# A change to a kernel

A Trainium2 kernel in raw Bass. Each change is traced through the code before it is run; then its result is given, and at the end why.

## The inputs

From the reference program:

~~~python
kernel_name = 'mk_macaron_d1_jaxref_r4_fd6251'
_drawn_inputs = setup_inputs
def setup_inputs(seed: int=0):
    np.random.seed(seed)
    _w = jnp.asarray
    def _L0_attn_setup():
        import jax, jax.numpy as jnp
        import numpy as np
        D_MODEL = 512
        N_HEADS = 16
        SEQ_LEN = 512
        BATCH = 2
        BIAS_MAX = 8.0
        def alibi_bias(n_heads, seq_len, dtype):
            pos = jnp.arange(1 - seq_len, 1, dtype=dtype)
            m = jnp.arange(1, n_heads + 1, dtype=dtype) * (BIAS_MAX / n_heads)
            slopes = 1.0 / 2.0 ** m
            return pos[None, :] * slopes[:, None]
        key = jax.random.key(seed)
        k1, k2, k3 = jax.random.split(key, 3)
        s = 1.0 / np.sqrt(D_MODEL)
        x = jax.random.normal(k1, (BATCH, SEQ_LEN, D_MODEL), dtype=jnp.float32)
        Wqkv = jax.random.normal(k2, (3 * D_MODEL, D_MODEL), dtype=jnp.float32) * s
        b_qkv = jnp.zeros((3 * D_MODEL,), dtype=jnp.float32)
        Wout = jax.random.normal(k3, (D_MODEL, D_MODEL), dtype=jnp.float32) * s
        b_out = jnp.zeros((D_MODEL,), dtype=jnp.float32)
        return {'x': x, 'Wqkv': Wqkv, 'b_qkv': b_qkv, 'Wout': Wout, 'b_out': b_out}
    _L0_attn_in = _L0_attn_setup()
    def _L0_ffn_setup():
        import jax, jax.numpy as jnp
        import numpy as np
        B, S, H, I, E, K = (4, 1024, 512, 256, 32, 4)
        key = jax.random.key(seed)
        k1, k2, k3, k4, k5, k6 = jax.random.split(key, 6)
        hidden_states = jax.random.normal(k1, (B, S, H), dtype=jnp.float32)
        topk_idx = jax.random.randint(k2, (B * S, K), 0, E)
        w = jax.random.uniform(k3, (B * S, K), dtype=jnp.float32)
        topk_weight = w / jnp.sum(w, axis=-1, keepdims=True)
        scale = 0.02
        gate_weight = jax.random.normal(k4, (E, I, H), dtype=jnp.float32) * scale
        up_weight = jax.random.normal(k5, (E, I, H), dtype=jnp.float32) * scale
        down_weight = jax.random.normal(k6, (E, H, I), dtype=jnp.float32) * scale
        return {'hidden_states': hidden_states, 'gate_weight': gate_weight, 'up_weight': up_weight, 'down_weight': down_weight, 'topk_idx': topk_idx, 'topk_weight': topk_weight}
    _L0_ffn_in = _L0_ffn_setup()
    _d = {'L0_attn_x': _L0_attn_in['x'], 'L0_attn_Wqkv': _L0_attn_in['Wqkv'], 'L0_attn_b_qkv': _L0_attn_in['b_qkv'], 'L0_attn_Wout': _L0_attn_in['Wout'], 'L0_attn_b_out': _L0_attn_in['b_out'], 'L0_ffn_gate_weight': _L0_ffn_in['gate_weight'], 'L0_ffn_up_weight': _L0_ffn_in['up_weight'], 'L0_ffn_down_weight': _L0_ffn_in['down_weight'], 'L0_ffn_topk_idx': _L0_ffn_in['topk_idx'], 'L0_ffn_topk_weight': _L0_ffn_in['topk_weight']}
    _x0 = _d['L0_attn_x']
    _d['L0_attn_x'] = jax.random.normal(jax.random.fold_in(jax.random.key(seed), 1), (8, 512, 512), dtype=_x0.dtype)
    del _x0
    return _d
def setup_inputs(seed=0):
    import zlib
    import numpy as np
    out = dict(_drawn_inputs(seed))
    spreads = {'L0_attn_b_qkv': (0.0, 0.1), 'L0_attn_b_out': (0.0, 0.1)}
    factors = {'L0_ffn_gate_weight': 3.013,
     'L0_ffn_up_weight': 2.941,
     'L0_ffn_down_weight': 2.949,
     'L0_ffn_topk_weight': 6.257}
    for name, (base, spread) in spreads.items():
        noise = np.random.default_rng([zlib.crc32(name.encode()), seed]).standard_normal(out[name].shape)
        drawn = base * np.exp(spread * noise) if base else spread * noise
        out[name] = jnp.asarray(drawn.astype(out[name].dtype))
    for name, factor in factors.items():
        out[name] = (out[name] * factor).astype(out[name].dtype)
    return out
~~~

## The kernel

This version passes the check below. Parts that the changes do not touch are left out, as marked.

~~~python
from contextlib import ExitStack
import concourse.bass as bass
from concourse import mybir
P = 128
ALU = mybir.AluOpType
ACT = mybir.ActivationFunctionType
AX = mybir.AxisListType
F32 = mybir.dt.float32
F32R = mybir.dt.float32r
BF16 = mybir.dt.bfloat16
I32 = mybir.dt.int32
T, D, E, K, I = 4096, 512, 32, 4, 256
B, S, H, HD = 8, 512, 16, 32
# ... lines 14 to 17 left out
DC = D // P
# ... lines 19 to 21 left out
NS = 4
SLOT0 = 4
EPS = 1e-5
NEG = -1e30
# ... lines 26 to 33 left out
C_ID, C_MQ, C_MK, C_ONE, C_KEEP = 0, P, 2 * P, 3 * P, 4 * P
C_TRI, C_ROW, C_COL, C_END = C_KEEP, C_KEEP + P, C_KEEP + P + 256, C_KEEP + P + 257
# ... lines 36 to 48 left out
def moments(v, spare, st, k):
    v.sem_inc(spare, 1)
    return v.bn_aggr(st[:, k, 6:8], st[:, k, 0:6])
def inverse_deviation(g, spare, done, turn, st, rstd):
    g.sem_inc(spare, 1)
    g.tensor_scalar(rstd[:, 0, :], st[:, :, 7], EPS, None, ALU.add).then_inc(done, 1)
    g.wait_ge(done, turn * 2 + 1)
    g.tensor_tensor(rstd[:, 0, :], rstd[:, 0, :], rstd[:, 1, :], ALU.pow).then_inc(done, 1)
def route(nc, tb, const_d, idx_d, wk_d, x_d, x1_d, xn_d):
    with ExitStack() as c:
        sb = lambda name, shape, dt=F32: c.enter_context(nc.sbuf_tensor(f"r_{name}", shape, dt))
        sem = lambda name: c.enter_context(nc.semaphore(f"r_{name}"))
# ... lines 61 to 71 left out
        prev, ends, nblk, first, last, off = (small[:, n, :] for n in range(6))
# ... lines 73 to 83 left out
        ps_pair = c.enter_context(nc.psum_tensor("r_ps_pair", [P, 2, NB], F32))
        s_in, s_v, s_cnt, s_pre = sem("in"), sem("v"), sem("cnt"), sem("pre")
        s_pos, s_eq, s_valp, s_valc = sem("pos"), sem("eq"), sem("valp"), sem("valc")
        s_mm, s_ln, s_spare, s_spare_g = sem("mm"), sem("ln"), tb["spare"]["v"], tb["spare"]["g"]
# ... lines 88 to 91 left out
        cst, cst_r = tb["cst"], sb("cst", [P, C_END - C_KEEP])
        def routing(column, n):
            return cst_r[:, ds(column - C_KEEP, n)]
        def row(n):
            return routing(C_ROW, n)
        with nc.Block() as block:
            @block.sync
            def _(sp):
                sp.dma_start(cst[:, :], const_d[:, 0:C_KEEP]).then_inc(s_in, 16)
                sp.dma_start(cst_r[:, :], const_d[:, C_KEEP:C_END]).then_inc(s_in, 16)
                sp.dma_start(idx[:, :], idx_d).then_inc(s_in, 16)
                for k in range(4):
                    sp.dma_start(xt[:, k, :], x_d[k * P:(k + 1) * P, :]).then_inc(s_x[k], 16)
                    sp.sem_inc(s_o[k], 16)
# ... lines 106 to 117 left out
            def _(v):
# ... lines 119 to 144 left out
                v.tensor_tensor(weq[:, :, :], tidxf[:, :].unsqueeze(2).to_broadcast([P, NT * K, E]),
                                row(E).unsqueeze(1).to_broadcast([P, NT * K, E]), ALU.is_equal).then_inc(s_weq, 1)
# ... lines 147 to 166 left out
                def chunk(q, h):
# ... lines 168 to 171 left out
                    v.tensor_tensor(eqc[:, h, :, :],
                                    posf[:, 1, ds(q * CH, CH)].unsqueeze(2).to_broadcast([P, CH, NB]),
                                    row(NB).unsqueeze(1).to_broadcast([P, CH, NB]),
# ... lines 175 to 192 left out
                ch.step(v.tensor_scalar(pair[:, 0, :], ps_pair[:, 1, :], float(J), -1.0, ALU.mult, ALU.add))
                ch.step(v.tensor_scalar(pair[:, 1, :], ps_pair[:, 0, :], 0.0, float(FAR), ALU.is_equal, ALU.mult))
                ch.step(v.tensor_tensor(pair[:, 0, :], pair[:, 0, :], ps_pair[:, 0, :], ALU.add))
                ch.step(v.tensor_tensor(pair[:, 0, :], pair[:, 0, :], pair[:, 1, :], ALU.add))
# ... lines 197 to 200 left out
                for h in range(2):
                    ch.step(v.tensor_scalar(trash[:, h:h + 1], routing(C_COL, 1), float(T + h * P), None, ALU.add))
                    ch.step(v.tensor_scalar(ends_of[:, :, h], ends_of[:, :, h], trash[:, h:h + 1], None, ALU.min))
                ch.step(v.tensor_copy(tb["tok"][:, :], pair[:, 0, :]))
                ch.step(v.tensor_tensor(ended[:, :, :], last[0:1, :].unsqueeze(1).to_broadcast([1, NB + 2, E]),
                                        cst_r[0:1, C_ROW - C_KEEP:C_ROW - C_KEEP + NB + 2].unsqueeze(2).to_broadcast([1, NB + 2, E]),
                                        ALU.is_le))
                ch.step(v.tensor_reduce(bt[:, 0, :], ended[:, :, :], AX.X, ALU.add))
# ... lines 209 to 212 left out
                ch.step(v.tensor_tensor_scan(bt[:, 2, :], bt[:, 1, :], bt[:, 1, :], 2.0, ALU.add, ALU.max))
                ch.step(v.tensor_scalar(bt[:, 4, :], cst_r[0:1, C_ROW - C_KEEP:C_ROW - C_KEEP + NB + 2],
                                        float(OB - 1), None, ALU.add))
# ... lines 216 to 218 left out
                ch.step(v.tensor_tensor(bt[:, 4, :], bt[:, 4, :], bt[:, 1, :], ALU.add))
                ch.step(v.tensor_scalar(bt[:, 4, :], bt[:, 4, :], -1.0, 16.0, ALU.add, ALU.mult))
# ... lines 221 to 225 left out
                ch.step(v.tensor_tensor(bt[:, 3, :], bt[:, 3, :], bt[:, 2, :], ALU.add))
                ch.step(v.tensor_scalar(bt[:, 3, :], bt[:, 3, :], float(WROW), float(SLOT0), ALU.mult, ALU.add))
# ... lines 228 to 250 left out
            def _(g):
# ... lines 252 to 259 left out
                ch.step(g.tensor_tensor(wd[:, :, :], part[:, :, 0, :], part[:, :, 1, :], ALU.add))
                ch.step(g.tensor_tensor(wd[:, :, :], wd[:, :, :], part[:, :, 2, :], ALU.add))
                ch.step(g.tensor_tensor(wd[:, :, :], wd[:, :, :], part[:, :, 3, :], ALU.add))
# ... lines 263 to 273 left out
            def _(pe):
                pe.sem_inc(s_mm, 2)
                pe.wait_ge(s_cnt, 1)
                pe.matmul(ps_cnt[:, 0, :], routing(C_TRI, P), cnt[:, :], start=True, stop=True)
                pe.matmul(ps_cnt[:, 1, :], cst[:, C_ONE:C_ONE + P], cnt[:, :], start=True,
                          stop=True).then_inc(s_pre, 1)
                def place(q, h, first, last):
                    pe.wait_ge(s_valp, q + 1)
                    pe.wait_ge(s_valc, q + 1)
                    for j in range(CH):
                        mm = pe.matmul(ps_pair[:, :, :].rearrange("p a n -> p (a n)"), eqp[:, h, j, :],
                                       val[:, h, j, :, :].rearrange("p a n -> p (a n)"),
                                       start=(first and j == 0), stop=(last and j == CH - 1),
                                       skip_group_check=True)
                    mm.then_inc(s_mm, 1)
# ... lines 289 to 295 left out
def moe(nc, tb, name, w_d, xn_d, x_d):
    with ExitStack() as c:
        sb = lambda n, shape, dt=F32: c.enter_context(nc.sbuf_tensor(f"{name}_{n}", shape, dt))
        ps = lambda n: c.enter_context(nc.psum_tensor(f"{name}_{n}", [P, 2, 512], F32))
        sem = lambda n: c.enter_context(nc.semaphore(f"{name}_{n}"))
# ... lines 301 to 304 left out
        xh, xl = sb("xh", [P, 2, DC, P], F32R), sb("xl", [P, 2, DC, P], F32R)
# ... lines 306 to 316 left out
        s_spare_a, s_spare_v, s_spare_s = (tb["spare"][e] for e in "avs")
# ... lines 318 to 322 left out
        ident = tb["cst"][:, C_ID:C_ID + P]
# ... lines 324 to 339 left out
        with nc.Block() as block:
            @block.sync
            def _(sp):
# ... lines 343 to 347 left out
                def load(b, r, h):
# ... lines 349 to 355 left out
                    with sp.Else():
                        sp.sem_inc(s_raw[h][r], 16)
# ... lines 358 to 364 left out
                def go(b, r):
# ... lines 366 to 368 left out
                    else:
                        want = sp.value_load(blk[0:1, 3, ds(b, 1)], min_val=0, max_val=16 * (NB // OB))
                        sp.wait_ge(s_sca[(r + OB - 1) % OB], want)
                        sp.sem_inc(s_spare_s, 1)
                    if not below(b, 2):
                        sp.wait_ge(s_sca[(r + OB - 2) % OB], landed(b - 2, (r + OB - 2) % OB))
                    sp.sem_inc(s_go, 1)
# ... lines 376 to 391 left out
            def _(g):
# ... lines 393 to 395 left out
                def gather(b, n, fetched):
                    g.wait_ge(s_it, fetched)
                    if not below(b, XB):
                        g.sem_inc(s_spare, 1)
                        g.wait_ge(s_xh, b - (XB - 1))
                    g.sem_inc(s_spare, 1)
                    g.indirect_dma_start(xg[:, n % XB, :], None, xn_d, bass.IndirectOffsetOnAxis(it[:, n:n + 1], 0),
                                         bounds_check=tok_max, oob_is_err=False).then_inc(s_gat[n % XB], 16)
                def scatter(b, n):
                    g.wait_ge(s_ob, b + 1)
                    g.sem_inc(s_spare, 1)
                    g.wait_ge(s_go, b + 1)
                    g.sem_inc(s_spare, 1)
                    g.indirect_dma_start(x_d, bass.IndirectOffsetOnAxis(it[:, n:n + 1], 0), ob[:, n % OB, :], None,
                                         compute_op=ALU.add).then_inc(s_sca[n % OB], 16)
# ... lines 411 to 433 left out
            def _(pe):
                def turn_x(b, j, r):
                    pe.wait_ge(s_gat[r], rounds(b, r) + 16)
                    if not below(b, 2):
                        pe.wait_ge(s_xl, b - 1)
                    for k in range(DC):
                        mm = pe.transpose(psx[:, j, k * P:(k + 1) * P], xg[:, r, k * P:(k + 1) * P], ident)
                    mm.then_inc(s_xt, 1)
                def gate_up(b, j, r, chunks):
                    at = pe.snap(slot[r], min_val=0, max_val=TOP)
# ... lines 444 to 450 left out
                    for k in chunks:
                        cols = ds(at + k * 2 * I, 2 * I)
                        for n, (x, w) in enumerate(((xh, wh), (xh, wl), (xl, wh))):
                            mm = pe.matmul(psg[:, j, :], x[:, j, k, :], w[:, cols],
                                           start=(k == 0 and n == 0), stop=(k == DC - 1 and n == 2))
                    if chunks[-1] == DC - 1:
                        mm.then_inc(s_gu, 1)
                def down(b, j, r):
                    at = pe.snap(slot[r], min_val=0, max_val=TOP)
# ... lines 460 to 463 left out
                    for k in range(IC):
                        cols = ds(at + (GU + k * D), D)
                        for n, (h, w) in enumerate(((hh, wh), (hh, wl), (hl, wh))):
                            mm = pe.matmul(pso[:, j, :], h[:, j, k, :], w[:, cols],
                                           start=(k == 0 and n == 0), stop=(k == IC - 1 and n == 2))
                    mm.then_inc(s_dn, 1)
                def turn_h(b, j):
# ... lines 471 to 473 left out
                    for k in range(IC):
                        mm = pe.transpose(psh[:, j, k * P:(k + 1) * P], hm[:, j, k * P:(k + 1) * P], ident)
                    mm.then_inc(s_ht, 1)
                slot = [pe.alloc_register(f"{name}_slot{r}") for r in range(NS)]
                def find_slot(b, r):
                    pe.reg_load(slot[r], blk[0:1, 2, ds(b, 1)])
                def turn(b, r):
# ... lines 481 to 484 left out
                    if there(b + 1):
                        turn_x(b + 1, 1 - j, (r + 1) % XB)
# ... lines 487 to 490 left out
                turn_x(0, 0, 0)
# ... lines 492 to 496 left out
            def _(a):
# ... lines 498 to 500 left out
                def weights_high(b, r, q):
                    at = a.snap(new[r], min_val=0, max_val=TOP)
                    if q in (0, 2):
                        a.wait_ge(s_raw[q // 2][r], (b - r) * (16 // NS) + 16)
                        a.sem_inc(s_spare_a, 1)
                        if q == 0 and not below(b, NS):
                            a.wait_ge(s_dn, b - (NS - 1))
                            a.sem_inc(s_spare_a, 1)
# ... lines 509 to 514 left out
                def rows_high(b, j, r):
                    e = a.snap(expert, min_val=0, max_val=E - 1)
                    a.wait_ge(s_xt, b + 1)
                    if not below(b, 2):
                        a.wait_ge(s_gu, b - 1)
                    a.activation(wcol[:, r:r + 1], xg[:, r, ds(e + D, 1)], ACT.Copy)
                    a.activation(xh[:, j, :, :], psx[:, j, :].rearrange("p (k n) -> p k n", k=DC),
                                 ACT.Copy).then_inc(s_xh, 1)
# ... lines 523 to 530 left out
                def result(b, j, r):
                    a.wait_ge(s_dn, b + 1)
                    if not below(b, OB):
                        a.sem_inc(s_spare_a, 1)
# ... lines 535 to 543 left out
                def turn(b, r):
# ... lines 545 to 547 left out
                    if there(b + 1):
                        rows_high(b + 1, 1 - j, (r + 1) % XB)
# ... lines 550 to 565 left out
                for b in range(3):
# ... lines 567 to 569 left out
                    if b == 0:
                        find_expert(0)
                        rows_high(0, 0, 0)
# ... lines 573 to 577 left out
            def _(v):
# ... lines 579 to 581 left out
                def weights_low(b, r, q):
                    at = v.snap(new[r], min_val=0, max_val=TOP)
                    v.wait_ge(s_wh[q], b + 1)
                    v.sem_inc(s_spare_v, 1)
# ... lines 586 to 597 left out
                def rows_low(b, j):
                    v.wait_ge(s_xh, b + 1)
                    v.tensor_tensor(xl[:, j, :, :], psx[:, j, :].rearrange("p (k n) -> p k n", k=DC),
# ... lines 601 to 632 left out
                        rows_low(0, 0)
                blocks(v, turn)
                product_low(NB - 1, 1)
def attend(nc, tb, d):
    NG, HG, TB = H // 4, 4, S // P
    CQ = 3 * D
# ... lines 639 to 645 stand in the diff
        for g in range(NG):
            if not (last and g >= 2):
                found += [("q", g), ("k", g)]
            if g == 1 and not last:
                found += [("x", t) for t in range(TB)]
            if g == 3 and not last:
                found += [("v", t) for t in range(TB)]
            if not (last and g == 3):
# ... lines 654 to 662 left out
    class Bank:
# ... lines 664 to 668 left out
        def number(self, name, i):
            return self.base + self.order.index((name, i))
        def bank(self, name, i):
            return (self.order.index((name, i)) + (0 if self.first else N0)) % 2
# ... lines 673 to 680 left out
        def freed(self, name, i):
            return self.reads(self.order.index((name, i)) - 1)
        def read(self, name, i):
            return self.reads(self.order.index((name, i)) + 1)
    with ExitStack() as c:
        sb = lambda n, shape, dt=F32: c.enter_context(nc.sbuf_tensor(f"a_{n}", shape, dt))
        ps = lambda n, shape: c.enter_context(nc.psum_tensor(f"a_{n}", shape, F32))
        sem = lambda n: c.enter_context(nc.semaphore(f"a_{n}"))
        cst = tb["cst"]
        ident = cst[:, C_ID:C_ID + P]
# ... lines 691 to 697 stand in the diff
        bias_r, brow = biases[0:H, :, :], biases[32:34, :, :]
        xt = sb("xt", [P, TB, D])
        xn = sb("xn", [P, RX, D])
        free = sb("free", [P, 1])
        xth, xtl = sb("xth", [P, DC, S], F32R), sb("xtl", [P, DC, S], F32R)
        vt = sb("vt", [P, TB, D])
        mx = sb("mx", [P, 2, HG * TB])
        small = sb("small", [34, P], F32R)
        ones2 = small[32:34, :]
        mh, ml = biases[64:64 + HG * TB, 0, 0:P], small[0:HG * TB, :]
        pt = [sb("pt0", [P, HG, S]), sb("pt1", [P, HG, S - P])]
        ct = sb("ct", [P, S])
        cth, ctl = sb("cth", [P, DC, S], F32R), sb("ctl", [P, DC, S], F32R)
        x2 = sb("x2", [P, TB, D])
        st, rstd = sb("st", [P, 2, 4, 8]), sb("rstd", [P, 2, 2, 4])
        s_spare_v, s_spare_g, s_spare_s = (tb["spare"][e] for e in "vgs")
        with ExitStack() as c1:
            bias, ones_r = xt[0:H, 0, :], qk3[0:H, 0, 0, :]
            rows, rows_l, ones = xt[32:33, 1:3, :], xth[32:33, 0:2, :], xt[32:34, 0, 0:P]
            sem1 = lambda n: c1.enter_context(nc.semaphore(f"a_{n}"))
            s_wh, s_wl, s_rows, s_in, s_c, s_bh, s_bl = (sem1(n) for n in ("wh", "wl", "rows", "in", "c", "bh", "bl"))
            s_ld = [sem1(f"ld{r}") for r in range(RY)]
            pieces = [(k, n) for n in range(4) for k in range(DC)]
            half = lambda w, k, n: wqkv[w][:, k, n * D:(n + 1) * D] if n < 3 else wout[w][:, k, :]
            with nc.Block() as block:
                @block.sync
                def _(sp):
                    for i, (k, n) in enumerate(pieces):
# ... lines 726 to 729 left out
                    sp.wait_ge(s_c, 2)
                    for row in (0, 1):
                        for st_, at in ((stq, 3 * HD), (stk, 3 * HD + 2)):
                            sp.dma_start(raw(st_[at + row:at + row + 1, :, :]),
                                         raw(qk3[0:2 * HG, 0, 0, :])).then_inc(s_rows, 16)
# ... lines 735 to 738 left out
                def _(a):
# ... lines 740 to 742 left out
                    for i, (k, n) in enumerate(pieces):
# ... lines 744 to 747 left out
                    a.activation(bqk[:, 0:DC], bqk[:, 0:DC], ACT.Copy, scale=SCALE)
                    a.activation(biases[32:33, :, :], rows, ACT.Copy).then_inc(s_bh, 1)
                @block.vector
                def _(v):
                    for i, (k, n) in enumerate(pieces):
# ... lines 753 to 759 left out
                def _(g):
                    g.memset(ones, 1.0)
                    g.memset(bias_r[:, 1, :].bitcast(F32), 1.0).then_inc(s_c, 1)
                    g.wait_ge(s_c, 1)
                    g.tensor_copy(ones2, ones)
                    g.tensor_copy(ones_r, bias_r[:, 1, :].bitcast(F32)).then_inc(s_c, 1)
                    g.wait_ge(s_c, 2)
                    g.wait_ge(s_in, 48)
# ... lines 768 to 774 stand in the diff
        s_xin = sem("xin")
        s_st, s_mom, s_rd, s_xn = sem("st"), sem("mom"), sem("rd"), sem("xn")
        s_w, s_wfa, s_wfd = sem("w"), sem("wfa"), sem("wfd")
        s_xh, s_qc, s_qh, s_stk = sem("xh"), sem("qc"), sem("qh"), sem("stk")
        s_a, s_am, s_mh, s_mr = sem("a"), sem("am"), sem("mh"), sem("mr")
        s_b, s_e, s_pv = sem("b"), sem("e"), sem("pv")
# ... lines 781 to 786 left out
        with nc.Block() as block:
            @block.sync
            def _(sp):
                def load_x(b):
                    if not (whole(b) and b == 0):
                        sp.wait_ge(s_xn, b * TB)
                    sp.sem_inc(s_spare_s, 1)
                    sp.dma_start(xt[:, :, :], d["x1"][ds(b * S, S), :].rearrange("(t p) n -> p t n", p=P)
                                 ).then_inc(s_xin, 16)
                def stacks(u, g4):
                    slot = (g4 % 2) * HG
# ... lines 798 to 800 left out
                    for j in range(HG):
                        rows = slice(j * HD, (j + 1) * HD)
                        for n, to in enumerate((stq, stk)):
                            sp.dma_start(raw(to[0:3 * HD, slot + j, :]), raw(qk3[rows, n, :, :])).then_inc(s_stk, 16)
                    for r in range(2):
                        sp.dma_start(raw(stk[3 * HD + r:3 * HD + r + 1, slot:slot + HG, :]),
                                     raw(bias_r[g4 * HG:(g4 + 1) * HG, r, :])).then_inc(s_stk, 16)
                def residual(b):
                    if not (whole(b) and b == 0):
                        sp.wait_ge(s_x2o, b * 16)
                        sp.sem_inc(s_spare_s, 1)
                        sp.wait_ge(s_n2, b * TB + 1)
                        sp.sem_inc(s_spare_s, 1)
                    sp.dma_start(x2[:, :, :], d["x1"][ds(b * S, S), :].rearrange("(t p) n -> p t n", p=P)
                                 ).then_inc(s_xr, 16)
                def batch(b):
                    last = whole(b)
                    for g in range(NG):
                        if g == 0 and not last:
                            load_x(b + 1)
                        if not (last and g >= 2):
                            stacks(b * NG + (g + 2), (g + 2) % NG)
# ... lines 823 to 831 left out
            def _(g):
# ... lines 833 to 835 left out
                def split_context(b, g4):
                    u = b * NG + g4
                    g.wait_ge(s_ct, u + 1)
                    g.sem_inc(s_spare_g, 1)
                    g.wait_ge(s_w, b * NU + N0)
                    g.sem_inc(s_spare_g, 1)
                    g.tensor_copy(cth[:, g4, :], ct[:, :]).then_inc(s_cc, 1)
                    g.wait_ge(s_cc, u + 1)
                    g.tensor_tensor(ctl[:, g4, :], ct[:, :], cth[:, g4, :].bitcast(F32),
                                    ALU.subtract).then_inc(s_ch, 1)
                def outputs(b):
                    at = ds(b * S, S)
                    inverse(b, 1, s_mom2, s_rd2)
                    g.wait_ge(s_x2, b + 1)
                    g.sem_inc(s_spare_g, 1)
                    g.dma_start(d["x2"][at, :].rearrange("(t p) n -> p t n", p=P), x2[:, :, :]).then_inc(s_x2o, 16)
                    for t in range(TB):
                        g.wait_ge(s_n2, b * TB + (t + 2))
                        g.sem_inc(s_spare_g, 1)
                        g.dma_start(d["xn"][ds(b * S + t * P, P), 0:D], xn[:, t % RX, :]).then_inc(s_n2o[t % RX], 16)
# ... lines 856 to 864 stand in the diff
                    batch(b)
                batch(B - 1)
                g.wait_ge(s_x2o, 16 * B)
                for r in range(RX):
                    g.wait_ge(s_n2o[r], stored(B, r))
            @block.tensor
            def _(pe):
                def take(bk, name, i):
                    acts, vecs = bk.freed(name, i)
                    for s, n in ((s_wfa, acts), (s_wfd, vecs)):
                        if not (bk.first and n == 0):
                            pe.wait_ge(s, n)
                    return psw[:, bk.bank(name, i), :]
                def product(out, lhs, rhs, chunks, begun=False):
                    for k in chunks:
                        for n, (p, q) in enumerate(((0, 0), (0, 1), (1, 0))):
                            mm = pe.matmul(out, lhs[p](k), rhs[q](k), start=(k == 0 and n == 0 and not begun),
                                           stop=(k == DC - 1 and n == 2))
                    return mm
                def biased(out, which, lhs, rhs):
                    pe.matmul(out, ones2, brow[:, which, :], start=True, stop=False)
                    return product(out, lhs, rhs, range(DC), begun=True)
                def turn_x(bk, nb, t):
                    out = take(bk, "x", t)
                    pe.wait_ge(s_xn, nb * TB + (t + 1))
                    for k in range(DC):
                        mm = pe.transpose(out[:, k * P:(k + 1) * P], xn[:, t % RX, k * P:(k + 1) * P], ident)
                    mm.then_inc(s_w, 1)
                def project(out, g4, n, chunks):
                    cols = slice(n * D + g4 * P, n * D + (g4 + 1) * P)
                    return product(out, [lambda k, w=w: w[:, k, cols] for w in wqkv],
                                   [lambda k, x=x: x[:, k, :] for x in (xth, xtl)], chunks)
                def scores_row(u, slot, j, *tiles):
                    h = slot * HG + j
                    for t in tiles:
                        n = j * TB + t
                        if not (below(u, 1) and n < 2):
# ... lines 902 to 910 stand in the diff
                    pe.transpose(out[0:HG * TB, 0:P], mx[:, slot, :], ident).then_inc(s_w, 1)
                def values(bk, tiles):
                    for t in tiles:
                        out = take(bk, "v", t)
                        biased(out, 0, [lambda k, x=x: x[:, k, t * P:(t + 1) * P] for x in (xth, xtl)],
                               [lambda k, w=w: w[:, k, 2 * D:3 * D] for w in wqkv]).then_inc(s_w, 1)
                def output(bk, b):
                    pe.wait_ge(s_ch, b * NG + NG)
                    for t in range(TB):
                        out = take(bk, "o", t)
                        biased(out, 1, [lambda k, x=x: x[:, k, t * P:(t + 1) * P] for x in (cth, ctl)],
                               [lambda k, w=w: w[:, k, :] for w in wout]).then_inc(s_w, 1)
                def context(u, g, kt, part):
                    if part == 0:
                        pe.wait_ge(s_e, u * 16 + (kt * HG + HG + 1))
                        if kt == 0 and not below(u, 1):
                            pe.wait_ge(s_ct, u)
                    for j in range(HG):
                        at = (g * HG + j) * HD
                        mm = pe.matmul((psc, pss)[part][j * HD:(j + 1) * HD, kt * P:S],
                                       cst[:, C_ONE:C_ONE + HD] if part else vt[:, kt, at:at + HD],
                                       pt[kt % 2][:, j, 0:S - kt * P], start=(kt == 0), stop=(kt == TB - 1),
# ... lines 933 to 939 stand in the diff
                        pe.wait_ge(s_wfa, b * TB + TB)
                    for kt in range(TB):
# ... lines 942 to 990 stand in the diff
                pe.sem_inc(s_pv, 1)
                for t in range(TB):
                    turn_x(bk, 0, t)
                pe.wait_ge(s_wfd, TB)
                for g in range(2):
                    for n, name in enumerate("qk"):
                        project(take(bk, name, g), g, n, range(DC)).then_inc(s_w, 1)
                pe.wait_ge(s_stk, STK)
                for j in range(HG):
                    scores_row(0, 0, j, *range(TB))
                turn_maxima(bk, 0, 0, 0)
                values(bk, range(TB))
# ... lines 1003 to 1006 left out
            def _(a):
                def high(bk, u, i, g4, n):
                    name = "qk"[n]
                    a.wait_ge(s_w, bk.number(name, i) + 1)
                    if not below(u, 1):
                        a.wait_ge(s_stk, u * STK)
# ... lines 1013 to 1020 stand in the diff
                                     ACT.Copy).then_inc(s_xh, 1)
                def values(bk):
                    for t in range(TB):
                        a.wait_ge(s_w, bk.number("v", t) + 1)
                        a.activation(vt[:, t, :], psw[:, bk.bank("v", t), :], ACT.Copy).then_inc(s_wfa, 1)
                def probabilities(u, kt):
                    for j in range(HG):
                        n = kt * HG + j
                        a.wait_ge(s_b, u * 16 + (n + 1))
                        if j == 0:
                            a.wait_ge(s_pv, u * 4 + kt)
                        a.activation(pt[kt % 2][:, j, 0:S - kt * P], psb[:, n % 2, 0:S - kt * P],
                                     ACT.Exp).then_inc(s_e, 1)
                def maxima(u, slot):
                    a.wait_ge(s_mh, u * 2 + 2)
                    for r, m in enumerate((mh, ml)):
                        at = 3 * HD + 2 + r
                        a.dma_start(raw(stq[at:at + 1, slot * HG:(slot + 1) * HG, :].rearrange(
                            "a h (t q) -> a (h t) q", q=P)), raw(m)).then_inc(s_mr, 16)
                def batch(b):
                    last, bk = whole(b), Bank(b)
                    for g in range(NG):
                        u = b * NG + g
                        for kt in range(TB):
# ... lines 1045 to 1059 stand in the diff
                maxima(0, 0)
                values(bk)
                with a.Fori(0, B - 1) as b:
                    batch(b)
                batch(B - 1)
            @block.vector
            def _(v):
                def means(b):
                    v.wait_ge(s_xin, b * 16 + 16)
                    for t in range(TB):
                        ins = v.bn_stats(st[:, 0, t, 0:6], xt[:, t, :])
                    ins.then_inc(s_st, 1)
                    v.wait_ge(s_st, b + 1)
                    for t in range(TB):
                        ins = moments(v, s_spare_v, st[:, 0, :, :], t)
                    ins.then_inc(s_mom, 1)
# ... lines 1076 to 1078 left out
                def row(bk, b, t):
                    if t == 0:
                        v.wait_ge(s_rd, b * 2 + 2)
                    if t >= RX:
                        v.wait_ge(s_w, bk.number("x", t - RX) + 1)
                    elif not bk.first:
                        v.wait_ge(s_n2o[t], stored(b - 1, t))
                    normed(xn[:, t % RX, :], xt[:, t, :], 0, t).then_inc(s_xn, 1)
                def row_low(bk, b, t):
                    v.wait_ge(s_xh, b * TB + (t + 1))
                    at = slice(t * P, (t + 1) * P)
                    v.tensor_tensor(xtl[:, :, at], psw[:, bk.bank("x", t), :].rearrange("p (k n) -> p k n", k=DC),
                                    xth[:, :, at].bitcast(F32), ALU.subtract).then_inc(s_wfd, 1)
                def low(bk, u, i, g4, n):
                    v.wait_ge(s_qc, u * 2 + (n + 1))
                    v.scalar_tensor_tensor(qk3[:, n, 2 - n, :], psw[:, bk.bank("qk"[n], i), :],
                                           bqk[:, n * DC + g4:n * DC + g4 + 1], qk3[:, n, 0, :].bitcast(F32),
                                           ALU.add, ALU.subtract).then_inc(s_wfd, 1)
                    if n:
                        v.memset(free[:, :], 0.0).then_inc(s_qh, 1)
                def maxima(u, slot, j):
# ... lines 1100 to 1107 stand in the diff
                    if not below(u, 1):
                        v.wait_ge(s_mr, u * 32)
                    v.tensor_scalar(mh, src, -1.0, None, ALU.mult).then_inc(s_mh, 1)
                    v.wait_ge(s_mh, u * 2 + 1)
                    v.scalar_tensor_tensor(ml, src, -1.0, mh.bitcast(F32), ALU.mult,
                                           ALU.subtract).then_inc(s_mh, 1)
                    v.wait_ge(s_mh, u * 2 + 2)
                    v.memset(free[:, :], 0.0).then_inc(s_wfd, 1)
                def normalise(u):
                    v.wait_ge(s_pv, u * 4 + 5)
                    if not below(u, 1):
                        v.wait_ge(s_ch, u)
                    v.reciprocal(ct[:, :], pss[:, :]).then_inc(s_rs, 1)
                    v.wait_ge(s_rs, u + 1)
                    v.tensor_tensor(ct[:, :], psc[:, :], ct[:, :], ALU.mult).then_inc(s_ct, 1)
                def output(bk, b):
                    v.wait_ge(s_xr, b * 16 + 16)
                    for t in range(TB + 1):
                        if t < TB:
                            v.wait_ge(s_w, bk.number("o", t) + 1)
                            v.tensor_tensor(x2[:, t, :], psw[:, bk.bank("o", t), :], x2[:, t, :],
                                            ALU.add).then_inc(s_wfd, 1)
                        if t:
                            v.wait_ge(s_wfd, bk.read("o", t - 1)[1])
# ... lines 1132 to 1134 left out
                    for t in range(TB):
                        ins = moments(v, s_spare_v, st[:, 1, :, :], t)
# ... lines 1137 to 1140 left out
                            v.wait_ge(s_n2o[t % RX], stored(b, t % RX) + 16)
                        elif whole(b):
                            v.wait_ge(s_n2o[t], stored(b, t))
                        normed(xn[:, t % RX, :], x2[:, t, :], 1, t).then_inc(s_n2, 1)
                def batch(b):
                    last, bk = whole(b), Bank(b)
                    for g in range(NG):
# ... lines 1148 to 1171 stand in the diff
                    output(bk, b)
                bk = Bank(None)
                v.sem_inc(s_n2, 1)
                means(0)
                for t in range(TB + 2):
                    if t >= 2:
                        row_low(bk, 0, t - 2)
                    if t < TB:
                        row(bk, 0, t)
                for u in range(2):
                    for n in range(2):
                        low(bk, u, u, u, n)
                for j in range(HG):
                    maxima(0, 0, j)
# ... lines 1186 to 1198 left out
def macaron(nc, x, idx, wk, w, wqkv, bqk, bvo, wout, const, bias, out):
    with ExitStack() as c:
        sb = lambda n, shape, dt=F32: c.enter_context(nc.sbuf_tensor(n, shape, dt))
        tb = {"cst": sb("cst", [P, C_KEEP]),
              "tok": sb("tok", [P, NB], I32),
              "blk": sb("blk", [1, 4, NB + 2], I32)}
        tb["spare"] = {e: c.enter_context(nc.semaphore(f"spare_{e}")) for e in "vags"}
# ... lines 1206 to 1214 left out
def constants():
    import numpy as np
    c, r = np.zeros((P, C_END), np.float32), np.arange(P)
    c[:, C_ID:C_ID + P] = np.eye(P)
    c[:, C_MQ:C_MQ + P] = np.where(r[None, :] > r[:, None], NEG, 0.0)
    c[:, C_MK:C_MK + P] = np.where(r[:, None] > r[None, :], NEG, 0.0)
# ... lines 1221 to 1225 left out
def alibi():
# ... lines 1227 to 1229 left out
    return (np.arange(1 - S, 1, dtype=np.float32)[None, :] * slopes[:, None]).astype(np.float32)
def kernel(L0_attn_x, L0_attn_Wqkv, L0_attn_b_qkv, L0_attn_Wout, L0_attn_b_out, L0_ffn_gate_weight,
# ... lines 1232 to 1237 left out
    gu = np.concatenate([turned(L0_ffn_gate_weight, DC), turned(L0_ffn_up_weight, DC)], -1)
    gu = gu.transpose(0, 2, 1, 3).reshape(E, P, GU)
    dn = turned(L0_ffn_down_weight, IC).transpose(0, 2, 1, 3).reshape(E, P, IC * D)
    chunked = lambda a: np.asarray(a).T.reshape(DC, P, -1).transpose(1, 0, 2)
    b_qkv = np.asarray(L0_attn_b_qkv)
    arrays = {
# ... lines 1244 to 1248 left out
        "bqk_in": put(b_qkv[:2 * D].reshape(2 * DC, P).T),
# ... lines 1250 to 1260 left out
    return r.results[0]["out"].reshape(B, S, D)
~~~

## The check

Each version is built for the chip and then run in the instruction-level simulator with its race detector on. The run must end, and the outputs must be finite and agree with the reference within bounds. A version can fail by a data race, a semaphore race, a deadlock, NaN or inf, wrong values, a read of memory that it has not written, or a refusal by the build. The simulator fills memory that was never written with NaN and refuses most reads of bytes that still belong to an earlier tile. The race detector takes semaphore waits and drains, with what follows from them, as order. Queue order serves between TensorE's matmuls and transposes, except in the row-tile case below; on another engine it does not order a compute instruction's write after an earlier compute instruction's read, whatever the distance. It also counts as data races, when nothing orders them, two engines on one PSUM bank and 32-partition quadrant, reads included; two matmuls from different row tiles of one tiling mode into one bank and quadrant; and two Pool instructions in which different Q7 cores both read or both write the same 16 partitions, the cores being counted from each operand's start partition. A wait on an engine's compute instruction covers its earlier compute instructions. Most reads of SBUF or PSUM bytes last written under another tensor's name are refused, padding included.

## Change 1, to the kernel above

~~~diff
--- before.py
+++ after.py
@@ -639,7 +639,7 @@
     STK = 16 * (2 * HG + 2)
     SCALE = float(HD) ** -0.5
     RX = TB
-    A_AT = [range(8, 16), range(6, 16), range(4, 16), range(4, 16)]
+    X_AT = {8: 0, 10: 1, 14: 2}
     RY = TB
     def uses(last):
         found = []
@@ -691,7 +691,7 @@
         wqkv = [sb(f"wqkv_{n}", [P, DC, CQ], F32R) for n in "hl"]
         wout = [sb(f"wout_{n}", [P, DC, D], F32R) for n in "hl"]
         bqk = sb("bqk", [P, 2 * DC])
-        masks = sb("masks", [P, 3, P], BF16)
+        masks, causal = sb("masks", [P, 2, P], BF16), cst[:, C_MQ:C_MK + P].bitcast(BF16)
         stq, stk = sb("stq", [KROWS, 2 * HG, S], F32R), sb("stk", [KROWS, 2 * HG, S], F32R)
         qk3 = sb("qk3", [P, 2, 3, S], F32R)
         biases = sb("biases", [64 + HG * TB, 2, S], F32R)
@@ -768,7 +768,12 @@
                     g.tensor_copy(bias_r[:, 0, :], bias).then_inc(s_c, 1)
                     g.wait_ge(s_c, 3)
                     g.tensor_tensor(bias_r[:, 1, :], bias, bias_r[:, 0, :].bitcast(F32), ALU.subtract)
-                    g.tensor_copy(masks[:, :, :], cst[:, C_ID:C_ID + 3 * P].rearrange("p (m n) -> p m n", m=3))
+                    g.tensor_copy(masks[:, 0, :], ident)
+                    g.tensor_copy(masks[:, 1, :], cst[:, C_MK:C_MK + P]).then_inc(s_c, 1)
+                    g.wait_ge(s_c, 4)
+                    g.tensor_copy(causal[:, S - P:S], cst[:, C_MQ:C_MQ + P]).then_inc(s_c, 1)
+                    g.wait_ge(s_c, 5)
+                    g.memset(causal[:, 0:S - P], 0.0)
                     g.memset(rstd[:, :, 1, :], -0.5)
         psa, psb, psw = ps("psa", [P, 2, S]), ps("psb", [P, 2, S]), ps("psw", [P, 2, S])
         psc, pss = ps("psc", [P, S]), ps("pss", [P, S])
@@ -856,9 +861,11 @@
                 def batch(b):
                     last = whole(b)
                     for g4 in range(NG):
+                        if g4:
+                            split_context(b, g4 - 1)
                         if g4 == 1 and not last:
                             inverse(b + 1, 0, s_mom, s_rd)
-                        split_context(b, g4)
+                    split_context(b, NG - 1)
                     outputs(b)
                 inverse(0, 0, s_mom, s_rd)
                 with g.Fori(0, B - 1) as b:
@@ -902,9 +909,7 @@
                             pe.wait_ge(s_am, u * 16 + (n - 1))
                         out = psa[:, t % 2, 0:(t + 1) * P]
                         pe.matmul(out, stq[0:3 * HD + 2, h, t * P:(t + 1) * P], stk[0:3 * HD + 2, h, 0:(t + 1) * P],
-                                  start=True, stop=False)
-                        pe.matmul(psa[:, t % 2, t * P:(t + 1) * P], masks[:, 0, :], masks[:, 1, :],
-                                  start=False, stop=True).then_inc(s_a, 1)
+                                  start=True, stop=True).then_inc(s_a, 1)
                 def turn_maxima(bk, u, i, slot):
                     out = take(bk, "m", i)
                     pe.wait_ge(s_am, u * 16 + 16)
@@ -933,7 +938,7 @@
                                        skip_group_check=True)
                     if part == 1:
                         mm.then_inc(s_pv, 1)
-                def attention(bk, b, g, qk_on, a_on):
+                def attention(bk, b, g, a_on, x_on):
                     u = b * NG + g
                     pe.wait_ge(s_mr, u * 32 + 32)
                     if g == 0:
@@ -942,49 +947,37 @@
                         for j in range(HG):
                             n, h = kt * HG + j, (g % 2) * HG + j
                             pe.wait_ge(s_e, u * 16 + n)
-                            out = psb[:, n % 2, 0:S - kt * P]
-                            pe.matmul(out, stk[:, h, kt * P:(kt + 1) * P], stq[:, h, kt * P:S],
-                                      start=True, stop=False)
-                            pe.matmul(psb[:, n % 2, 0:P], masks[:, 0, :], masks[:, 2, :],
+                            pe.matmul(psb[:, n % 2, 0:S - kt * P], stk[:, h, kt * P:(kt + 1) * P],
+                                      stq[:, h, kt * P:S], start=True, stop=False)
+                            pe.matmul(psb[:, n % 2, 0:P], masks[:, 0, :], masks[:, 1, :],
                                       start=False, stop=True).then_inc(s_b, 1)
-                            if kt == 0 and qk_on:
-                                if j == 0:
-                                    k_out = take(bk, "k", g)
-                                mm = project(k_out, (g + 2) % NG, 1, (j,))
-                                if j == HG - 1:
-                                    mm.then_inc(s_w, 1)
                             if kt and j % 2:
                                 context(u, g, kt - 1, j // 2)
-                            if a_on and n in A_AT[g]:
-                                if n == A_AT[g][0]:
+                            if a_on:
+                                if n == 0:
                                     pe.wait_ge(s_stk, u * STK + 2 * STK)
-                                i = A_AT[g].index(n)
-                                scores_row(u + 1, (g + 1) % 2, i // TB, i % TB)
+                                scores_row(u + 1, (g + 1) % 2, n // TB, n % TB)
+                            if x_on and n in X_AT:
+                                turn_x(bk, b + 1, X_AT[n])
+                    if x_on:
+                        turn_x(bk, b + 1, TB - 1)
                     for part in (0, 1):
                         context(u, g, TB - 1, part)
                 def batch(b):
                     last, bk = whole(b), Bank(b)
                     for g in range(NG):
                         u = b * NG + g
-                        qk_on, a_on = not (last and g >= 2), not (last and g == 3)
-                        if qk_on:
-                            out = take(bk, "q", g)
-                            if g == 2:
-                                pe.wait_ge(s_wfd, bk.read("x", TB - 1)[1])
-                            project(out, (g + 2) % NG, 0, range(DC)).then_inc(s_w, 1)
-                        attention(bk, b, g, qk_on, a_on)
+                        if not (last and g >= 2):
+                            for n, name in enumerate("qk"):
+                                out = take(bk, name, g)
+                                if g == 2 and n == 0:
+                                    pe.wait_ge(s_wfd, bk.read("x", TB - 1)[1])
+                                project(out, (g + 2) % NG, n, range(DC)).then_inc(s_w, 1)
+                        a_on = not (last and g == 3)
+                        attention(bk, b, g, a_on, g == 1 and not last)
                         if a_on:
                             if g == 3:
-                                values(bk, (0, 1))
-                            for j in range(HG):
-                                scores_row(u + 1, (g + 1) % 2, j,
-                                           *[t for t in range(TB) if j * TB + t >= len(A_AT[g])])
-                                if g == 1 and j and not last:
-                                    turn_x(bk, b + 1, j - 1)
-                                if g == 3 and j < 2:
-                                    values(bk, (2 + j,))
-                            if g == 1 and not last:
-                                turn_x(bk, b + 1, TB - 1)
+                                values(bk, range(TB))
                             turn_maxima(bk, u + 1, g, (g + 1) % 2)
                     output(bk, b)
                 bk = Bank(None)
@@ -1013,8 +1006,8 @@
                     a.activation(qk3[:, n, 0:2 + n:1 + n, :],
                                  psw[:, bk.bank(name, i), :].unsqueeze(1).to_broadcast([P, 2, S]), ACT.Identity,
                                  bias=bqk[:, n * DC + g4:n * DC + g4 + 1]).then_inc(s_qc, 1)
-                def rows_high(bk, b):
-                    for t in range(TB):
+                def rows_high(bk, b, some):
+                    for t in some:
                         a.wait_ge(s_w, bk.number("x", t) + 1)
                         a.activation(xth[:, :, t * P:(t + 1) * P],
                                      psw[:, bk.bank("x", t), :].rearrange("p (k n) -> p k n", k=DC),
@@ -1045,15 +1038,15 @@
                             if kt < 2 and not (last and g >= 2):
                                 high(bk, u + 2, g, (g + 2) % NG, kt)
                             probabilities(u, kt)
-                        if g == 1 and not last:
-                            rows_high(bk, b + 1)
+                            if g == 1 and kt >= 2 and not last:
+                                rows_high(bk, b + 1, range(kt * 2 - 4, kt * 2 - 2))
                         if g == 3 and not last:
                             values(bk)
                         if not (last and g == 3):
                             maxima(u + 1, (g + 1) % 2)
                 bk = Bank(None)
                 a.sem_inc(s_e, 1)
-                rows_high(bk, 0)
+                rows_high(bk, 0, range(TB))
                 for u in range(2):
                     for n in range(2):
                         high(bk, u, u, u, n)
@@ -1100,8 +1093,10 @@
                     for t in range(TB):
                         n = j * TB + t
                         v.wait_ge(s_a, u * 16 + (n + 1))
-                        v.tensor_reduce(mx[:, slot, n:n + 1], psa[:, t % 2, 0:(t + 1) * P], AX.X,
-                                        ALU.max).then_inc(s_am, 1)
+                        v.sem_inc(s_spare_v, 1)
+                        v.tensor_tensor_reduce(psa[:, t % 2, 0:(t + 1) * P], psa[:, t % 2, 0:(t + 1) * P],
+                                               causal[:, S - (t + 1) * P:S], 1.0, 3 * NEG, ALU.add, ALU.max,
+                                               mx[:, slot, n:n + 1]).then_inc(s_am, 1)
                 def negated(bk, u, i):
                     src = psw[0:HG * TB, bk.bank("m", i), 0:P]
                     v.wait_ge(s_w, bk.number("m", i) + 1)
@@ -1148,24 +1143,22 @@
                         u = b * NG + g
                         if not (last and g >= 2):
                             low(bk, u + 2, g, (g + 2) % NG, 0)
-                        if not (last and g >= 2):
-                            low(bk, u + 2, g, (g + 2) % NG, 1)
-                        if g == 1 and not last:
-                            means(b + 1)
-                        if last and g == 3:
+                        if not (last and g == 3):
+                            for j in range(HG):
+                                maxima(u + 1, (g + 1) % 2, j)
+                                if j == 0 and not (last and g >= 2):
+                                    low(bk, u + 2, g, (g + 2) % NG, 1)
+                                if g == 0 and j == 1 and not last:
+                                    means(b + 1)
+                                if g == 1 and not last:
+                                    for t in (2 * (j % 2), 2 * (j % 2) + 1):
+                                        if j < 2:
+                                            row(bk, b + 1, t)
+                                        else:
+                                            row_low(bk, b + 1, t)
+                        if g == 3:
                             normalise(u)
-                        else:
-                            for j in range(HG):
-                                if g == 3 and j == len(A_AT[g]) // TB:
-                                    normalise(u)
-                                maxima(u + 1, (g + 1) % 2, j)
-                                if g == 1 and not last:
-                                    if j >= 2:
-                                        row_low(bk, b + 1, j - 2)
-                                    row(bk, b + 1, j)
-                            if g == 1 and not last:
-                                for t in (2, 3):
-                                    row_low(bk, b + 1, t)
+                        if not (last and g == 3):
                             negated(bk, u + 1, g)
                         if g < 3:
                             normalise(u)
~~~

### Trace

1. The hunks in order.
- `A_AT` is replaced by `X_AT = {8: 0, 10: 1, 14: 2}`.
- `masks` shrinks to [P, 2, P]; `causal` is a BF16 view of `cst` columns 128 to 383.
- GpSimd setup fills `masks[:, 0]`, `masks[:, 1]` and `causal`, with `s_c` counts 4 and 5.
- GpSimd `batch` delays `split_context` by one group.
- `scores_row` loses the mask matmul; `s_a` moves to the single matmul.
- `attention` runs all 16 `scores_row` calls inside the loop, and `turn_x` at n = 8, 10, 14 and after the loop.
- TensorE `batch` projects q and k up front.
- `rows_high` is split into pairs at kt = 2, 3.
- `maxima` becomes `tensor_tensor_reduce`, writing `psa` in place, accumulator to `mx`.
- VectorE `batch` is reordered: `means` moves to g = 0, `row` and `row_low` go in pairs.

2. Shape of `causal`. 256 fp32 columns give 512 bf16 columns, equal to S. As bf16 elements, 0..255 cover C_MQ and 256..511 cover C_MK. `causal[:, 384:512]` is the upper half of C_MK's bytes. For t = 3 the slice is `causal[:, 0:512]`; for t = 0 it is `causal[:, 384:512]`. The last 128 columns always meet the diagonal tile, with NEG where key exceeds query. The values match the removed matmul.

3. Setup order on GpSimd. Is C_MK read before it is overwritten? The copy into `masks[:, 1, :]` increments `s_c` to 4, and `g.wait_ge(s_c, 4)` precedes the write of `causal[:, 384:512]`. That copy reads C_MQ, bytes 512..1023, and writes bytes 1280..1535, so they do not overlap. `g.wait_ge(s_c, 5)` precedes the memset of elements 0..383, bytes 512..1279. All bytes stay under the name `cst`. The identity and C_ONE columns are untouched, so the second `moe` keeps `ident`. The readers sit in the next Block; the order across Blocks is not among the printed lines, and `rstd` depends on it equally.

4. Operands of `tensor_tensor_reduce`. One tensor input is in PSUM and one in SBUF. The Trainium skill, "PSUM — Partial Sum Buffer", allows VectorE at most one tensor input from PSUM and only 4-byte writes into it. `psa` is fp32, so both rules hold. `mx` is fp32 SBUF. The seed 3 * NEG = -3e30 is finite and below every masked score.

5. The new write into `psa`. TensorE row n reuses bank t % 2 after `pe.wait_ge(s_am, u * 16 + (n - 1))`, the count reached when reduce n - 2 finishes. The Trainium skill, "VectorE: DVE Perf Modes", says an op that writes out its accumulator is two instructions, a main one and an accumulator read. The increment stands on the whole call; how the builder attaches it is not printed. The queue is in order, and the accumulator read follows the main one. The matmul has `start=True`, so it overwrites what VectorE left. `mx[:, slot]` from group u - 1 was read by `turn_maxima`; `negated` waited on `s_w` for it earlier on VectorE, which orders the rewrite.

6. `psw` order. `uses` lists q, k, then x0..x3 at g = 1, v0..v3 at g = 3, then m. TensorE issues q, k, x, m at g = 1 and q, k, v, m at g = 3, the same sequence. `s_wfd` increments on VectorE run low q, low k (at `s_qh` time), row_low 0..3, `negated`, matching the list.

7. Does g = 1 deadlock? TensorE at n = 8 runs scores row 8, then `turn_x(0)`, needing `s_xn` for row 0 and q freed. VectorE gives rows 0, 1 after maxima j = 0 and low k, rows 2, 3 after j = 1; these need only scores 0..7. `take` for x1 at n = 10 needs k read, done at j = 0. ScalarE reaches `rows_high(0, 1)` after `probabilities(u, 2)`, n = 8..11; x0 and x1 are already issued. At n = 12 TensorE waits for `s_e`, met by exp 10. `row_low` 0, 1 follow maxima j = 2, needing score 11. `turn_x(2)` at n = 14 needs `row_low(0)`, and score 14 waits for reduce 12, which VectorE reaches after `row_low(1)`; that needs only ScalarE's pair. x3 follows the loop. `rows_high(2, 3)` follows exp 15. No cycle forms.

8. `s_stk` at n = 0. TensorE waits for (u + 2) * STK, the stacks of group u + 1, issued a group earlier. `high(u + 2)` waits for the same count before rewriting `qk3`. ScalarE runs `high(k)` after `probabilities(u, 0)`; low k follows maxima j = 0, which needs scores 0..3 only. The waits at the head of `stacks` are left out. Can stacks(u + 2) increments cross the TensorE wait? They follow `s_qh` from low k, which follows maxima j = 0, which follows score row 0, issued after that wait. For `last and g == 2`, the wait is 32 * STK, the full total of 32 groups.

9. `xth` and `xtl` overwritten earlier at g = 1. Their readers are the projections q, k of g = 1, now both ahead of `turn_x(0)` on TensorE. `rows_high` waits on `s_w` for x(t), which covers them. `row_low` waits on `s_xh`, behind the same chain. The g = 2 projection keeps its wait on `bk.read("x", TB - 1)[1]`.

10. `means` at g = 0, `inverse` after `split_context(b, 0)`. `load_x(b + 1)` is issued at g = 0 after `s_xn` reaches (b + 1) * 4, already met. `st[:, 0]` and `rstd[:, 0]` were last used before batch b's rows on VectorE. GpSimd: split 0 needs `normalise` of g = 0, which VectorE runs before g = 1; then `inverse` gives `s_rd` = 2(b + 1) + 2 for `row`. Split 0 also waits for `s_w >= b * NU + N0`, the previous outputs, long done. Four splits per batch remain, so `s_ch` counts hold.

11. `xn` rewritten earlier. `row` waits on `s_n2o[t]` for `stored(b - 1, t)` with its argument b + 1, the stores of the preceding outputs; that line is unchanged and names a final count. Those stores depend only on the previous batch.

12. g = 3. VectorE runs all maxima, `normalise`, `negated`. TensorE finishes contexts, then `values` take banks freed by ScalarE, whose `vt` writes wait on `s_w` of v(t), behind the last context matmul. `normalise` needs `s_ch >= u` from split 2, which needs only `normalise(u - 1)`. For last g = 3 `normalise` alone runs.

13. `psb` masks. Index 1 now holds C_MK, the former index 2. Space falls by 256 bytes.

14. Weighing. No race, cycle or wrong value was found. The riskiest new access is VectorE's in-place write of `psa` against the next matmul into that bank, closed by `pe.wait_ge(s_am, u * 16 + (n - 1))`. The remaining doubt is the builder's acceptance of `tensor_tensor_reduce` with these operands. The forecast is a pass.

Verdict before the run: it passes the check (chance of passing: 70 in 100).

### Result

The version passed the check. It also gave the right result on a Trainium2 chip.

## Why change 1 passed

A near version failed with a data race:

~~~text
RaceCondition: Single-core race (core 0)
WRITE(cst) without proper synchronization with prior op READ(cst) which is Pool instruction #413, but this WRITE is only synchronized with Pool instructions through #410.
Prior Instruction I-5512 :  PL TensorCopy out=[dt.bfloat16@a_masks_set+128:[[256, 128], [1, 128]]] in=[dt.float32@cst_set+256:[[512, 128], [1, 128]]] 
Current Instruction I-5513 :  PL TensorCopy out=[dt.bfloat16@cst_set+640:[[1024, 128], [1, 128]]] in=[dt.float32@cst_set+128:[[512, 128], [1, 128]]]  update:S[a_c]++1
~~~

From that version to this one:

~~~diff
--- before.py
+++ after.py
@@ -770,7 +770,8 @@
                     g.tensor_tensor(bias_r[:, 1, :], bias, bias_r[:, 0, :].bitcast(F32), ALU.subtract)
                     g.tensor_copy(masks[:, 0, :], ident)
-                    g.tensor_copy(masks[:, 1, :], cst[:, C_MK:C_MK + P])
+                    g.tensor_copy(masks[:, 1, :], cst[:, C_MK:C_MK + P]).then_inc(s_c, 1)
+                    g.wait_ge(s_c, 4)
                     g.tensor_copy(causal[:, S - P:S], cst[:, C_MQ:C_MQ + P]).then_inc(s_c, 1)
-                    g.wait_ge(s_c, 4)
+                    g.wait_ge(s_c, 5)
                     g.memset(causal[:, 0:S - P], 0.0)
                     g.memset(rstd[:, :, 1, :], -0.5)
~~~

`causal` is a BF16 view laid over the C_MQ and C_MK columns of `cst`, so the GpSimd setup overwrites constants that it still has to read. `causal[:, S - P:S]` is bytes 1280 to 1535 of each row, the upper half of C_MK (bytes 1024 to 1535), which `g.tensor_copy(masks[:, 1, :], cst[:, C_MK:C_MK + P])` reads just before.

The deciding rule comes from the check and the message: outside TensorE, queue order does not order a compute instruction's write after an earlier compute instruction's read. This version puts `.then_inc(s_c, 1)` on that copy and `g.wait_ge(s_c, 4)` before the write.

The near version lacked both. Its message names the pair: I-5512 reads `cst_set+256` in float32, which is C_MK, and I-5513 writes `cst_set+640` in bfloat16, byte 1280. The write was synchronized only through #410, while the read is #413.

The extra increment moves the wait before the memset from 4 to 5. That memset covers bytes 512 to 1279, so it must follow the read of C_MQ (bytes 512 to 1023). Once `route` has loaded these columns, the kernel before the change only reads them in the printed lines and needed no such wait. No chip run of the near version is given; this version was run on one, and its result was right.

The trace in hindsight. The forecast was right. Step 3 decided it: it asked whether C_MK is read before it is overwritten and closed on `g.wait_ge(s_c, 4)`, which the near version had only after that write, before the memset. Its byte ranges recount correctly. Four sentences are inexact on recount, and none changes the verdict. Step 6 puts low k's `s_wfd` at `s_qh` time, but it rides the `scalar_tensor_tensor` ahead of the memset that raises `s_qh`. Step 9 names only the g = 1 projections as readers of `xth` and `xtl`; the other projections and `values` read them too, earlier on TensorE. Step 10 says `st[:, 0]` and `rstd[:, 0]` were last used before batch b's rows, but `row` waits on `s_rd` and passes index 0 to `normed`, so those rows are the last use. Step 12 says `values` take banks freed by ScalarE; v0 and v1 take the banks of q and k, which VectorE's `low` frees through `s_wfd`.

Step 14 ranked the `psa` write as the riskiest access; the near run points instead at the `cst` overwrite. The result settles the builder's acceptance of `tensor_tensor_reduce` and the in-place `psa` write. Among the steps resting on left-out lines or a guess: 3 (order across Blocks), 5 (where the increment attaches), 6 (`Bank.reads`), 8 (the waits heading `stacks`), 11 (`stored`).

To carry over. When a change lays a new view over existing constants and fills it on GpSimd, work out the byte ranges of each write. Check that every earlier read of those bytes is ordered before the write by semaphore waits and drains, with what follows from them (for a compute instruction's read, a wait on its own increment or on that of a later compute instruction of the same engine serves), and that where an increment is added, later counts on its semaphore move up with it.
